# A change to a kernel

A Trainium2 kernel in Tile for eight cores. Each change is traced through the code before it is run; then its result is given, and at the end why.

## The inputs

From the reference program:

~~~python
kernel_name = 'mk_adj_preln_d4_adj_r2_1638ee'
~~~

The reference program's inputs, by name, type and shape, before any split over the cores:

~~~text
x: bfloat16 [3327, 64]
adj: bfloat16 [3327, 3327]
L0_gnn_W1: bfloat16 [64, 64]
L0_gnn_wih1: bfloat16 [192, 64]
L0_gnn_whh1: bfloat16 [192, 64]
L0_gnn_bih1: bfloat16 [192]
L0_gnn_bhh1: bfloat16 [192]
L0_gnn_W2: bfloat16 [64, 64]
L0_gnn_wih2: bfloat16 [192, 64]
L0_gnn_whh2: bfloat16 [192, 64]
L0_gnn_bih2: bfloat16 [192]
L0_gnn_bhh2: bfloat16 [192]
L1_gnn_W: bfloat16 [64, 64]
L1_gnn_att_self: bfloat16 [8, 8]
L1_gnn_att_neigh: bfloat16 [8, 8]
L1_gnn_bias: bfloat16 [8, 8]
L2_gnn_W0: bfloat16 [64, 64]
L2_gnn_b0: bfloat16 [64]
L2_gnn_W1: bfloat16 [64, 64]
L2_gnn_b1: bfloat16 [64]
L2_gnn_W2: bfloat16 [64, 64]
L2_gnn_b2: bfloat16 [64]
L3_gnn_weight: bfloat16 [64, 64]
L3_gnn_bias: bfloat16 [64]
~~~

## The kernel

This version passes the check below.

~~~python
import contextlib
import numpy as np
import ml_dtypes
import concourse.bass as bass
import concourse.tile as tile
from concourse import mybir
from concourse.expressions_rust import smin
F32 = mybir.dt.float32
BF = mybir.dt.bfloat16
U16 = mybir.dt.uint16
U32 = mybir.dt.uint32
I32 = mybir.dt.int32
ALU = mybir.AluOpType
ACTF = mybir.ActivationFunctionType
AX = mybir.AxisListType
ET = mybir.EngineType
N, D = 3327, 64
P, T, RK = 104, 4, 8
ROWS = P * T
HR = ROWS // 2
NT = RK * T
SLOTS = RK * ROWS
BASE = [ROWS * r for r in range(7)] + [N - ROWS]
KC, RM = 4, 32
ZROW = 4096
GAP = 1e-5
EPS = 1e-5
RS_A = 0.375 ** 0.2
RS_MAGIC = float(round(0x5F375A86 + np.log2(RS_A) * 2.0 ** 23))
RS_1 = -10.0 * RS_A ** 2 / 3.0
RS_0 = 5.0 * RS_A ** 4
def input_shard_spec():
    return {}
def _consts():
    i = np.arange(P)
    parts = {}
    cols = []
    def add(name, a):
        full = np.zeros((128, a.shape[1]), np.float32)
        full[: a.shape[0]] = a
        parts[name] = (sum(c.shape[1] for c in cols), a.shape[1])
        cols.append(full)
    later = (i[:, None] > i[None, :]).astype(np.float32)
    add("ident", np.eye(128))
    add("rank1", 128.0 * np.eye(P) - later)
    onehot = np.zeros((P, 63))
    onehot[:, 31] = 1.0
    add("onehot", onehot)
    k = np.arange(128)
    tile_of = np.where(k % 32 < RK, T * (k % 32) + k // 32, -1)
    add("latert", -(tile_of[:, None] > np.arange(NT)[None, :]).astype(np.float32))
    add("prefix", 1.0 - later - np.eye(P))
    add("ones", np.ones((128, 128)))
    add("iota1", np.tile(np.arange(1, RM + 1)[None, :], (P, 1)))
    add("block", (np.arange(64)[:, None] // 8 == np.arange(8)[None, :]).astype(np.float32))
    add("dup", (i[:, None] != P - 1).astype(np.float32))
    pack = np.concatenate(cols, 1).astype(ml_dtypes.bfloat16)
    return pack, parts
def kernel(tc, ins, outs):
    nc = tc.nc
    pid = nc.sync.partition_id()
    base = smin(pid * ROWS, N - ROWS)
    out = outs[0]
    x, adj = ins["x"], ins["adj"]
    pack_np, parts = _consts()
    pack_d = nc.inline_tensor(pack_np, name="cpack")
    feats_d = nc.dram_tensor("feats_d", [ZROW + 1, 72], BF)
    V, A, G, PE, SP = nc.vector, nc.scalar, nc.gpsimd, nc.tensor, nc.sync
    with contextlib.ExitStack() as es:
        cst = es.enter_context(tc.sbuf_pool(name="cst", bufs=1))
        big = es.enter_context(tc.sbuf_pool(name="big", bufs=1))
        wk = es.enter_context(tc.sbuf_pool(name="wk", bufs=2))
        pT = es.enter_context(tc.psum_pool(name="pT", bufs=2))
        pU = es.enter_context(tc.psum_pool(name="pU", bufs=2))
        pG = es.enter_context(tc.psum_pool(name="pG", bufs=2))
        pS = es.enter_context(tc.psum_pool(name="pS", bufs=2))
        ev0 = big.tile([P, RK, T * D], BF, name="ev0")
        evh = {(s, h): big.tile([P, RK, 2 * D], BF, name=f"ev{s}{h}") for s in ("h1", "h3", "ya", "yb", "h4", "x4") for h in range(2)}
        fview = feats_d[0:SLOTS, :].rearrange("(r t p) f -> p r t f", r=RK, t=T, p=P)
        cc = es.enter_context(tc.collective(
            replica_groups=[list(range(RK))],
            shared_outs=[ev0[:]] + [e[:] for e in evh.values()] + [feats_d[:, :]], sems=15))
        es.enter_context(tc.manual_schedule(engines={ET.PE, ET.Activation, ET.DVE, ET.Pool, ET.SP}))
        sem_i = [0]
        def send(dst, src, pat):
            s = cc.sems[sem_i[0]]
            sem_i[0] += 1
            inc = cc.remote_dma_broadcast_einops(dst, src, remote_sem=s, repeat=pat)
            return (s, inc, dst)
        def arrive(tok):
            cc.wait_inc(tok[0], tok[1], acquire=[tok[2]])
        def weave(ga, gb, lag=1):
            for _ in range(lag):
                next(ga, None)
            live = [ga, gb]
            while live:
                for g in list(live):
                    try:
                        next(g)
                    except StopIteration:
                        live.remove(g)
        def with_bg(g, *bs):
            for _ in g:
                for b in bs:
                    next(b, None)
                yield
        def run(g):
            for _ in g:
                pass
        x_loc = cst.tile([P, T, D], BF, name="x_loc")
        cp = cst.tile([128, pack_np.shape[1]], BF, name="cp")
        rows = big.tile([P, T, N + 1], BF, name="rows")
        adj_loc = adj[bass.ds(base, ROWS), :].rearrange("(t p) j -> p t j", p=P)
        r27 = cst.tile([P, T, P], BF, name="r27")
        wg, wihr, whhr, wh = {}, {}, {}, {}
        def load(ap, shape, nm, eng=SP):
            w = cst.tile(shape, BF, name=nm)
            eng.dma_start(out=w[:], in_=ap)
            return w
        def load_gru(l, eng):
            wihr[l] = load(ins[f"L0_gnn_wih{l}"][:, :].rearrange("(g p) f -> p g f", p=64), [64, 3, 64], f"wih{l}", eng)
            whhr[l] = load(ins[f"L0_gnn_whh{l}"][:, :].rearrange("(g p) f -> p g f", p=64), [64, 3, 64], f"whh{l}", eng)
        def load_gru_w(l, eng):
            wg[l] = load(ins[f"L0_gnn_W{l}"][:, :], [64, 64], f"wg{l}", eng)
        def load_gru_b(l, eng):
            bih, bhh = ins[f"L0_gnn_bih{l}"], ins[f"L0_gnn_bhh{l}"]
            eng.dma_start(out=wh[l][64:65, 64:256], in_=bih[:].rearrange("(o d) -> o d", o=1))
            eng.dma_start(out=wh[l][65:66, 64:192], in_=bhh[0:128].rearrange("(o d) -> o d", o=1))
            eng.dma_start(out=wh[l][65:66, 0:64], in_=bhh[128:192].rearrange("(o d) -> o d", o=1))
        A.dma_start(out=cp[:], in_=pack_d[:, :])
        load_gru(1, A)
        SP.dma_start(out=x_loc[:], in_=x[bass.ds(base, ROWS), :].rearrange("(t p) f -> p t f", p=P))
        for t in range(2):
            SP.dma_start(out=rows[:, t, 0:N], in_=adj_loc[:, t, :])
        V.memset(r27[:, :, P - 1:P], 0.0)
        warm = cst.tile([128, 416], BF, name="warm")
        V.memset(warm[:], 0.0)
        zrow = cst.tile([1, 72], BF, name="zrow")
        V.memset(zrow[:], 0.0)
        wact = cst.tile([P, 1], F32, name="wact")
        A.activation(wact[:], warm[0:P, 0:1], ACTF.Tanh)
        for l in (1, 2):
            wh[l] = cst.tile([66, 256], BF, name=f"wh{l}")
            V.memset(wh[l][:], 0.0)
        load_gru_w(1, A)
        load_gru_b(1, A)
        def C(name, k=P):
            o, w = parts[name]
            return cp[0:k, o:o + w]
        ident = C("ident")[:, 0:P]
        id64 = C("ident", 64)[:, 0:64]
        ones1 = C("ones")[0:1, 0:P]
        nbias = cst.tile([P, 1], F32, name="nbias")
        V.memset(nbias[:], -3584.0)
        hTs = [cst.tile([66, HR], BF, name=f"hT{k}") for k in range(2)]
        for k in range(2):
            V.memset(hTs[k][64:66, :], 1.0)
        keys = [big.tile([P, SLOTS, 2], U16, name=f"keys{k}") for k in range(2)]
        for k in range(2):
            V.memset(keys[k][:, 2911:2912, 1], 0)
        def key_iota(k):
            G.iota(keys[k][:, 0:2912, 0], pattern=[[1, 2912]], base=0, channel_multiplier=0)
            G.iota(keys[k][:, 2912:3328, 0], pattern=[[1, 416]], base=2912, channel_multiplier=0)
        key_iota(0)
        key_iota(1)
        def ln_gen(xin, outb, nm, h=2):
            st = wk.tile([P, h, 6], F32, name=f"{nm}_st")
            for t in range(h):
                V.bn_stats(st[:, t, :], xin[:, t, :])
            mv = wk.tile([P, h, 2], F32, name=f"{nm}_mv")
            for t in range(h):
                V.bn_aggr(mv[:, t, :], st[:, t, :])
            yield
            ve = wk.tile([P, h], F32, name=f"{nm}_ve")
            V.tensor_scalar(out=ve[:], in0=mv[:, :, 1], scalar1=EPS, scalar2=None, op0=ALU.add)
            d = wk.tile([P, h, D], F32, name=f"{nm}_d")
            V.tensor_tensor(out=d[:], in0=xin, in1=mv[:, :, 0:1].to_broadcast([P, h, D]), op=ALU.subtract)
            y0 = wk.tile([P, h], F32, name=f"{nm}_y0")
            V.tensor_scalar(out=y0[:].bitcast(I32), in0=ve[:].bitcast(I32), scalar1=-0.5, scalar2=RS_MAGIC,
                            op0=ALU.mult, op1=ALU.add)
            yield
            s = wk.tile([P, h], F32, name=f"{nm}_s")
            V.tensor_tensor(out=s[:], in0=y0[:], in1=y0[:], op=ALU.mult)
            yield
            w = wk.tile([P, h], F32, name=f"{nm}_w")
            V.tensor_tensor(out=w[:], in0=s[:], in1=ve[:], op=ALU.mult)
            yield
            q = wk.tile([P, h], F32, name=f"{nm}_q")
            V.scalar_tensor_tensor(out=q[:], in0=w[:], scalar=RS_1, in1=w[:], op0=ALU.add, op1=ALU.mult)
            yield
            y = wk.tile([P, h], F32, name=f"{nm}_y")
            V.scalar_tensor_tensor(out=y[:], in0=q[:], scalar=RS_0, in1=y0[:], op0=ALU.add, op1=ALU.mult)
            yield
            V.scalar_tensor_tensor(out=outb, in0=d[:], scalar=0.0,
                                   in1=y[:].unsqueeze(2).to_broadcast([P, h, D]), op0=ALU.max, op1=ALU.mult)
        def small(shape, dt=F32):
            return pS.tile(shape, dt, name="small")
        def tps(shape):
            return pT.tile(shape, BF, name="trp")
        def upsum(h):
            return pU.tile([128, HR], F32, name="ups")
        ATILES = [4 * r + t for r in range(RK) for t in (0, 1)]
        BTILES = [4 * r + t for r in range(RK) for t in (2, 3)]
        def hop_mm(ps, H, M, h, tiles, first, last):
            for q, jt in enumerate(tiles):
                hf = q % 2
                PE.matmul(ps[hf * 64:hf * 64 + 64, :], H(jt), M[:, jt, h * HR:(h + 1) * HR],
                          start=first and q < 2, stop=last and q >= len(tiles) - 2, skip_group_check=True)
        def halves(s):
            def H(jt):
                r, t = divmod(jt, T)
                return evh[s, t // 2][:, r, (t % 2) * D:(t % 2 + 1) * D]
            return H
        def hop(H, M, mid=None, fill=None):
            pa, pb = upsum(0), upsum(1)
            hop_mm(pa, H, M, 0, ATILES, True, False)
            hop_mm(pb, H, M, 1, ATILES, True, False)
            hop_mm(pa, H, M, 0, BTILES, False, True)
            ua = usb(0, pa)
            hop_mm(pb, H, M, 1, BTILES[:10], False, False)
            if mid:
                mid(ua)
            hop_mm(pb, H, M, 1, BTILES[10:], False, True)
            ub = usb(1, pb)
            return ua, ub
        def evac(dst, src, eng):
            if eng == 0:
                V.tensor_copy(out=dst, in_=src)
            else:
                A.copy(out=dst, in_=src)
        def tr_local(h, hl, eng=1, early=False):
            ps = pG.tile([64, HR], BF, name="pg") if early else small([64, HR], BF)
            for t in range(2):
                PE.transpose(ps[:, t * P:(t + 1) * P], hl[:, t * D:(t + 1) * D], ident)
            evac(hTs[h][0:64, :], ps[:], eng)
            return hTs[h]
        def usb(h, ps, eng=1):
            u = wk.tile([128, HR], BF, name=f"u_sb{h}")
            evac(u[:], ps[:], eng)
            return u
        h0l = cst.tile([P, T, D], BF, name="h0l")
        g_ln0 = ln_gen(x_loc[:], h0l[:], "ln0", T)
        run(g_ln0)
        V.memset(rows[:, 2, 0:1], 0.0)
        tok0 = send(ev0[:], h0l[:].rearrange("p t f -> p (t f)"), "R p f -> S p R f")
        arrive(tok0)
        for t in range(2, T):
            SP.dma_start(out=rows[:, t, 0:N], in_=adj_loc[:, t, :])
        load_gru(2, SP)
        load_gru_w(2, SP)
        load_gru_b(2, SP)
        wa = load(ins["L1_gnn_W"][:, :], [64, 64], "wa")
        atts = cst.tile([64, 2], BF, name="atts")
        SP.dma_start(out=atts[:, 0:1], in_=ins["L1_gnn_att_self"][:, :].rearrange("h (d o) -> (h d) o", o=1))
        SP.dma_start(out=atts[:, 1:2], in_=ins["L1_gnn_att_neigh"][:, :].rearrange("h (d o) -> (h d) o", o=1))
        wl2 = [load(ins[f"L2_gnn_W{k}"][:, :], [64, 64], f"wl2_{k}") for k in range(3)]
        w3 = cst.tile([128, 64], BF, name="w3")
        SP.dma_start(out=w3[0:64, :], in_=ins["L3_gnn_weight"][:, :])
        SP.dma_start(out=w3[64:128, :], in_=ins["L3_gnn_weight"][:, :])
        brow = cst.tile([1, 5, 64], BF, name="brow")
        SP.dma_start(out=brow[:, 0, :], in_=ins["L1_gnn_bias"][:, :].rearrange("(o h) d -> o (h d)", o=1))
        for k in range(3):
            SP.dma_start(out=brow[:, 1 + k, :], in_=ins[f"L2_gnn_b{k}"][:].rearrange("(o d) -> o d", o=1))
        SP.dma_start(out=brow[:, 4, :], in_=ins["L3_gnn_bias"][:].rearrange("(o d) -> o d", o=1))
        SP.dma_start(out=feats_d[ZROW:ZROW + 1, :], in_=zrow[:])
        def H0(jt):
            r, t = divmod(jt, T)
            return ev0[:, r, t * D:(t + 1) * D]
        Wc, W2s, wTs = {}, [], {}
        def prep_gru(l):
            ps = small([64, 8, 64], BF)
            for g in range(3):
                PE.transpose(ps[:, g, :], wihr[l][:, g, :], id64)
                PE.transpose(ps[:, 3 + g, :], whhr[l][:, g, :], id64)
            for k in range(2):
                PE.transpose(ps[:, 6 + k, :], wg[l][:], id64)
            wT = wk.tile([64, 8, 64], BF, name="wT")
            A.copy(out=wT[:], in_=ps[:])
            A.copy(out=wh[l][0:64, 64:192], in_=wT[:, 3:5, :].rearrange("p g f -> p (g f)"))
            A.copy(out=wh[l][0:64, 0:64], in_=wT[:, 5, :])
            wTs[l] = wT
        def prep_gru_mm(l):
            wT = wTs[l]
            pw = small([128, 192])
            PE.matmul(pw[:], wT[:, 6:8, :].rearrange("p g f -> p (g f)"),
                      wT[:, 0:3, :].rearrange("p g f -> p (g f)"), start=True, stop=True)
            Wc[l] = cst.tile([128, 192], BF, name=f"Wc{l}")
            A.copy(out=Wc[l][:], in_=pw[:])
        W3s = cst.tile([128, 64], BF, name="W3s")
        Wf = cst.tile([64, 80], BF, name="Wf")
        grhs = cst.tile([64, 80], BF, name="grhs")
        def prep_att():
            attf = cst.tile([64, 2], F32, name="attf")
            V.tensor_copy(out=attf[:], in_=atts[:])
            V.tensor_copy(out=grhs[:, 0:64], in_=id64)
            V.tensor_scalar(out=grhs[:, 64:72], in0=C("block", 64), scalar1=attf[:, 1:2], scalar2=None, op0=ALU.mult)
            V.tensor_scalar(out=grhs[:, 72:80], in0=C("block", 64), scalar1=attf[:, 0:1], scalar2=None, op0=ALU.mult)
        def prep_rest():
            for k in range(3):
                ps = small([128, 64], BF)
                for hf in range(2):
                    PE.transpose(ps[hf * 64:hf * 64 + 64, :], wl2[k][:], id64)
                w = cst.tile([128, 64], BF, name=f"W2s{k}")
                A.copy(out=w[:], in_=ps[:])
                W2s.append(w)
            A.mul(W3s[:], w3[:], float(2.0 ** 27))
            ps = small([64, 64], BF)
            PE.transpose(ps[:], wa[:], id64)
            waT = wk.tile([64, 64], BF, name="waT")
            A.copy(out=waT[:], in_=ps[:])
            pw = small([64, 80])
            PE.matmul(pw[:], waT[:], grhs[:], start=True, stop=True)
            A.copy(out=Wf[:], in_=pw[:])
        adjT = big.tile([P, NT, ROWS], BF, name="adjT")
        def copy27(ti, eng):
            evac(r27[:, ti, 0:P - 1], rows[:, ti, 2808:2911], eng)
        def transposes(ti, plan, groups=range(4)):
            for g in groups:
                ps = tps([P, 8, P]) if g % 2 == 0 else small([P, 8, P], BF)
                for q in range(8):
                    r, t = divmod(8 * g + q, T)
                    s = BASE[r] + t * P
                    PE.transpose(ps[:, q, :], r27[:, ti, :] if 8 * g + q == 27 else rows[:, ti, s:s + P], ident)
                evac(adjT[:, 8 * g:8 * g + 8, ti * P:(ti + 1) * P], ps[:], plan[g])
        def dummy(n):
            ps = small([128, 416])
            for _ in range(n):
                PE.matmul(ps[:], warm[:, 0:128], warm[:], start=True, stop=True, skip_group_check=True)
        def hop1(ps, ti):
            o = (ti % 2) * P
            for jt in range(NT):
                hf = jt % 2
                PE.matmul(ps[hf * 64:hf * 64 + 64, o:o + P], H0(jt), adjT[:, jt, ti * P:(ti + 1) * P],
                          start=jt < 2 and ti % 2 == 0, stop=jt >= NT - 2 and ti % 2 == 1, skip_group_check=True)
        Vk = cst.tile([P, T, 8], F32, name="Vk")
        def key_copy(t, eng):
            kt = keys[t % 2]
            if eng is A:
                A.copy(out=kt[:, 0:2911, 1], in_=rows[:, t, 0:2911].bitcast(U16))
                A.copy(out=kt[:, 2912:3328, 1], in_=rows[:, t, 2911:3327].bitcast(U16))
            else:
                eng.tensor_copy(out=kt[:, 0:2911, 1], in_=rows[:, t, 0:2911].bitcast(U16))
                eng.tensor_copy(out=kt[:, 2912:3328, 1], in_=rows[:, t, 2911:3327].bitcast(U16))
        def top(t):
            V.max(out=Vk[:, t, :], in_=keys[t % 2][:].rearrange("p j b -> p (j b)").bitcast(F32))
        def gru_h(l, hT):
            pg = pG.tile([P, 2, 256], F32, name="pg")
            for t in range(2):
                PE.matmul(pg[:, t, :], hT[:, t * P:(t + 1) * P], wh[l][:], start=t == 0, stop=False, skip_group_check=True)
            return pg
        def gru_gen(l, h, u, pg, hl, o):
            for t in range(2):
                PE.matmul(pg[:, t, 64:256], u[:, t * P:(t + 1) * P], Wc[l][:], start=False, stop=t == 1, skip_group_check=True)
            tr = wk.tile([P, 2, D], F32, name=f"tr{h}")
            A.activation(tr[:], pg[:, :, 64:128], ACTF.Tanh, scale=0.5)
            tz = wk.tile([P, 2, D], F32, name=f"tz{h}")
            A.activation(tz[:], pg[:, :, 128:192], ACTF.Tanh, scale=0.5)
            yield
            t1 = wk.tile([P, 2, D], F32, name=f"t1{h}")
            V.scalar_tensor_tensor(out=t1[:], in0=tr[:], scalar=1.0, in1=pg[:, :, 0:64], op0=ALU.add, op1=ALU.mult)
            yield
            t2 = wk.tile([P, 2, D], F32, name=f"t2{h}")
            V.scalar_tensor_tensor(out=t2[:], in0=t1[:], scalar=0.5, in1=pg[:, :, 192:256], op0=ALU.mult, op1=ALU.add)
            n_ = wk.tile([P, 2, D], F32, name=f"n{h}")
            A.activation(n_[:], t2[:], ACTF.Tanh)
            z = wk.tile([P, 2, D], F32, name=f"z{h}")
            G.tensor_scalar(out=z[:], in0=tz[:], scalar1=0.5, scalar2=0.5, op0=ALU.mult, op1=ALU.add)
            om = wk.tile([P, 2, D], F32, name=f"om{h}")
            G.tensor_scalar(out=om[:], in0=tz[:], scalar1=-0.5, scalar2=0.5, op0=ALU.mult, op1=ALU.add)
            zh = wk.tile([P, 2, D], F32, name=f"zh{h}")
            G.tensor_tensor(out=zh[:], in0=z[:], in1=hl.rearrange("p (t f) -> p t f", t=2), op=ALU.mult)
            yield
            c = wk.tile([P, 2, D], F32, name=f"c{h}")
            V.tensor_tensor(out=c[:], in0=om[:], in1=n_[:], op=ALU.mult)
            yield
            V.tensor_tensor(out=o, in0=c[:], in1=zh[:], op=ALU.add)
            yield
        h1l = [cst.tile([P, 2 * D], BF, name=f"h1l{h}") for h in range(2)]
        tokh1 = [None, None]
        def gru1_gen(h, ps, pg):
            o = wk.tile([P, 2, D], F32, name=f"o{h}")
            yield from gru_gen(1, h, ps, pg, h0l[:].rearrange("p t f -> p (t f)")[:, h * 128:(h + 1) * 128], o[:])
            V.tensor_scalar(out=h1l[h][:], in0=o[:].rearrange("p t f -> p (t f)"), scalar1=0.0, scalar2=None, op0=ALU.max)
            tokh1[h] = send(evh["h1", h][:], h1l[h][:], "R p f -> S p R f")
        w3T = big.tile([P, NT, ROWS], BF, name="w3T")
        masked, cnt = set(), []
        def build_m(r):
            if r not in masked:
                masked.add(r)
                V.tensor_scalar(out=w3T[:, 4 * r:4 * r + 4, :], in0=adjT[:, 4 * r:4 * r + 4, :], scalar1=0.0, scalar2=128.0,
                                op0=ALU.not_equal, op1=ALU.mult)
        def count_gen():
            pc = pT.tile([128, ROWS], F32, name="trp")
            for r in range(RK):
                for t in range(T):
                    PE.matmul(pc[32 * t:32 * t + 32, :], C("onehot")[:, 31 - r:63 - r], w3T[:, 4 * r + t, :],
                              start=r == 0, stop=r == RK - 1, skip_group_check=True)
                if r % 2:
                    yield
            cs = cst.tile([128, ROWS], BF, name="cnt")
            A.copy(out=cs[:], in_=pc[:])
            cnt.append(cs)
        def w3_steps():
            for jt in range(NT - 1, -1, -1):
                acc = pT.tile([P, ROWS], F32, name="trp")
                PE.matmul(acc[:], C("latert", 128)[:, jt:jt + 1].to_broadcast([128, P]), cnt[0][:], start=True, stop=False, skip_group_check=True)
                PE.matmul(acc[:], C("rank1"), w3T[:, jt, :], start=False, stop=True, skip_group_check=True)
                dst = w3T[:, jt, :].bitcast(U16)
                if w3_eng[0] == "V" or (w3_eng[0] == "X" and jt % 2 == 0):
                    V.tensor_scalar(out=dst, in0=acc[:], scalar1=-3584.0, scalar2=0.0, op0=ALU.add, op1=ALU.max)
                else:
                    A.activation(dst, acc[:], ACTF.Relu, bias=nbias[:])
                yield
        w3_eng = ["A"]
        w3_it = w3_steps()
        def U(n, eng="A"):
            w3_eng[0] = eng
            for _ in range(n):
                next(w3_it, None)
        dummy(10)
        prep_gru(1)
        dummy(6)
        prep_gru_mm(1)
        dummy(4)
        psA, psB = upsum(0), upsum(1)
        h0f = h0l[:].rearrange("p t f -> p (t f)")
        copy27(0, 0)
        transposes(0, (0, 0, 0, 0), range(2))
        key_copy(0, A)
        hT = [tr_local(h, h0f[:, h * 128:(h + 1) * 128], 0, True) for h in range(2)]
        transposes(0, (0, 0, 0, 0), range(2, 4))
        pg1 = [gru_h(1, hT[h]) for h in range(2)]
        copy27(1, 0)
        transposes(1, (0, 1, 0, 1))
        key_copy(1, G)
        top(0)
        dummy(4)
        hop1(psA, 0)
        hop1(psA, 1)
        copy27(2, 1)
        uA = usb(0, psA)
        transposes(2, (1, 1, 1, 1), range(2))
        gA = gru1_gen(0, uA, pg1[0])
        next(gA)
        copy27(3, 1)
        transposes(2, (1, 1, 1, 1), range(2, 4))
        key_copy(2, G)
        top(1)
        transposes(3, (1, 1, 1, 1), range(2))
        hop1(psB, 2)
        transposes(3, (1, 1, 1, 1), range(2, 4))
        top(2)
        key_copy(3, G)
        hop1(psB, 3)
        uB = usb(1, psB)
        dummy(1)
        gB = gru1_gen(1, uB, pg1[1])
        next(gB)
        prep_gru(2)
        prep_gru_mm(2)
        build_m(7)
        prep_att()
        next(gB)
        next(gA)
        prep_rest()
        def dgen(n):
            while True:
                dummy(n)
                yield
        weave(gA, with_bg(gB, dgen(1)), 0)
        for h in range(2):
            arrive(tokh1[h])
        hT = [tr_local(h, h1l[h][:]) for h in range(2)]
        top(3)
        pg2 = [gru_h(2, hT[h]) for h in range(2)]
        w2T = big.tile([P, NT, ROWS], BF, name="rows")
        def build_w2(g, eng):
            a = adjT[:, 4 * g:4 * g + 4, :]
            if eng is A:
                A.activation(w2T[:, 4 * g:4 * g + 4, :], a, ACTF.Square)
            else:
                V.tensor_tensor(out=w2T[:, 4 * g:4 * g + 4, :], in0=a, in1=a, op=ALU.mult)
        def build_w2p(jt):
            G.tensor_tensor(out=w2T[:, jt, :], in0=adjT[:, jt, :], in1=adjT[:, jt, :], op=ALU.mult)
        x1 = cst.tile([P, T, D], F32, name="x1")
        ah = cst.tile([P, T, 16], BF, name="ah")
        fl = cst.tile([P, T, 72], BF, name="fl")
        tokf = [None, None]
        pfs = [None, None]
        def gru2_gen(h, ps, pg):
            o = wk.tile([P, 2, D], F32, name=f"o{h}")
            sl = slice(2 * h, 2 * h + 2)
            yield from gru_gen(2, h, ps, pg, h1l[h][:], o[:])
            V.scalar_tensor_tensor(out=x1[:, sl, :], in0=o[:], scalar=0.0, in1=x_loc[:, sl, :], op0=ALU.max, op1=ALU.add)
            yield
            h2l = wk.tile([P, 2, D], BF, name=f"h2l{h}")
            yield from ln_gen(x1[:, sl, :], h2l[:], f"ln{h}")
            yield
            hT = tr_local(h, h2l[:].rearrange("p t f -> p (t f)"))
            yield
            pf = small([P, 2, 80])
            for t in range(2):
                PE.matmul(pf[:, t, :], hT[0:64, t * P:(t + 1) * P], Wf[:], start=t == 0, stop=t == 1, skip_group_check=True)
            evac(fl[:, sl, :], pf[:, :, 0:72], h)
            tokf[h] = send(fview[:, :, sl, :], fl[:, sl, :], "R p t f -> S p R t f")
            pfs[h] = pf
        for jt in range(12, 19):
            build_w2p(jt)
        for g in range(3):
            build_w2(g, A)
        dummy(6)
        for r in range(6, -1, -1):
            build_m(r)
        Vb = Vk[:].rearrange("p t k -> p (t k)").bitcast(BF).rearrange("p (t k b) -> p t k b", t=T, b=2)[:, :, :, 1]
        Su = Vk[:].rearrange("p t k -> p (t k)").bitcast(U16).rearrange("p (t k b) -> p t k b", t=T, b=2)[:, :, :, 0]
        gapv = cst.tile([P, T], F32, name="gapv")
        multib = cst.tile([P, T], BF, name="multib")
        I0 = cst.tile([P, T], U32, name="I0")
        hi = cst.tile([P, T, KC], BF, name="hi")
        lo = cst.tile([P, T, KC], BF, name="lo")
        Im = cst.tile([128, 1], U32, name="Im")
        CT = cst.tile([RM, T, P], BF, name="CT")
        Mr = cst.tile([RM, KC], F32, name="Mr")
        Cm = cst.tile([P, T, RM], BF, name="Cm")
        def cand_gen():
            V.tensor_tensor(out=gapv[:], in0=Vb[:, :, 0], in1=Vb[:, :, 1], op=ALU.subtract)
            V.tensor_copy(out=hi[:], in_=Su[:, :, 0:KC])
            yield
            V.tensor_scalar(out=multib[:], in0=gapv[:], scalar1=GAP, scalar2=None, op0=ALU.is_le)
            V.tensor_tensor(out=lo[:], in0=Su[:, :, 0:KC], in1=hi[:], op=ALU.subtract)
            yield
            V.scalar_tensor_tensor(out=I0[:], in0=multib[:], scalar=float(ZROW), in1=Su[:, :, 0], op0=ALU.mult, op1=ALU.max)
            pp = small([P, T])
            for t in range(T):
                PE.matmul(pp[:, t:t + 1], C("prefix"), multib[:, t:t + 1], start=t == 0, stop=False, skip_group_check=True)
                for tp in range(t):
                    PE.matmul(pp[:, t:t + 1], C("ones")[:, 0:P], multib[:, tp:tp + 1], start=False, stop=t == T - 1 and tp == t - 1, skip_group_check=True)
            yield
            yield
            pos1 = wk.tile([P, T], BF, name="pos1")
            V.scalar_tensor_tensor(out=pos1[:], in0=pp[:], scalar=1.0, in1=multib[:], op0=ALU.add, op1=ALU.mult)
            yield
            V.tensor_tensor(out=Cm[:], in0=C("iota1").unsqueeze(1).to_broadcast([P, T, RM]),
                            in1=pos1[:].unsqueeze(2).to_broadcast([P, T, RM]), op=ALU.is_equal)
            yield
            pi = small([128, 1])
            for k in range(KC):
                for t in range(T):
                    sl = pi[k * RM:(k + 1) * RM, :]
                    PE.matmul(sl, Cm[:, t, :], hi[:, t, k:k + 1], start=t == 0, stop=False, skip_group_check=True)
                    PE.matmul(sl, Cm[:, t, :], lo[:, t, k:k + 1], start=False, stop=t == T - 1, skip_group_check=True)
            pc = small([RM, T, P], BF)
            for t in range(T):
                PE.transpose(pc[:, t, :], Cm[:, t, :], ident)
            yield
            yield
            V.tensor_copy(out=Im[:], in_=pi[:])
            A.copy(out=CT[:], in_=pc[:])
            yield
            pv = small([RM, KC])
            for t in range(T):
                PE.matmul(pv[:], Cm[:, t, :], Vb[:, t, 0:KC], start=t == 0, stop=t == T - 1)
            yield
            yield
            V.tensor_scalar(out=Mr[:], in0=pv[:], scalar1=-1.0, scalar2=1e10, op0=ALU.add, op1=ALU.mult)
        def gather(dst, idx):
            G.indirect_dma_start(out=dst, out_offset=None, in_=feats_d[:, :],
                                 in_offset=bass.IndirectOffsetOnAxis(ap=idx, axis=0))
        g0 = cst.tile([P, T, 72], BF, name="g0")
        gm = cst.tile([128, 72], BF, name="gm")
        def bgen(k):
            while True:
                U(1)
                for _ in range(k):
                    yield
        gens = [None, None]
        def mid2(ua):
            gens[0] = gru2_gen(0, ua, pg2[0])
            next(gens[0])
        _, ub = hop(halves("h1"), adjT, mid2)
        def sq_gen():
            for _ in range(4):
                yield
            for jt in range(19, 24):
                build_w2p(jt)
                yield
        def unit_gen():
            yield
            yield
            yield from count_gen()
            for _ in range(2):
                yield
                U(1)
        def few(n, k):
            for _ in range(n):
                U(1)
                for _ in range(k):
                    yield
        cg, sg = cand_gen(), sq_gen()
        weave(gens[0], with_bg(gru2_gen(1, ub, pg2[1]), cg, sg, unit_gen()), 0)
        run(cg)
        run(sg)
        for h in range(2):
            V.tensor_copy(out=ah[:, 2 * h:2 * h + 2, 0:8], in_=pfs[h][:, :, 72:80])
            V.tensor_tensor(out=ah[:, 2 * h:2 * h + 2, 8:16], in0=pfs[h][:, :, 72:80], in1=ah[:, 2 * h:2 * h + 2, 0:8], op=ALU.subtract)
        for h in range(2):
            arrive(tokf[h])
        gather(gm[:], Im[:])
        for t in range(T):
            gather(g0[:, t, :], I0[:, t:t + 1])
        U(1, "V")
        pr = small([RM, 8])
        for t in range(T):
            PE.matmul(pr[:], Cm[:, t, :], ah[:, t, 0:8], start=t == 0, stop=False, skip_group_check=True)
            PE.matmul(pr[:], Cm[:, t, :], ah[:, t, 8:16], start=False, stop=t == T - 1, skip_group_check=True)
        ar = wk.tile([RM, 8], F32, name="ar")
        A.copy(out=ar[:], in_=pr[:])
        U(2, "V")
        build_w2(6, A)
        U(3, "V")
        build_w2(7, A)
        U(2, "V")
        fm = pU.tile([RM, KC, 72], F32, name="ups")
        for k in range(KC):
            PE.matmul(fm[:, k, :], C("ident", 128)[:, k * RM:(k + 1) * RM], gm[:], start=k == 0, stop=k == KC - 1, skip_group_check=True)
        U(1)
        sc = wk.tile([RM, KC, 8], F32, name="sc")
        V.tensor_tensor(out=sc[:], in0=fm[:, :, 64:72], in1=ar[:].unsqueeze(1).to_broadcast([RM, KC, 8]), op=ALU.add)
        s2 = wk.tile([RM, KC, 8], F32, name="s2")
        V.scalar_tensor_tensor(out=s2[:], in0=sc[:], scalar=0.2, in1=sc[:], op0=ALU.mult, op1=ALU.max)
        s3 = wk.tile([RM, KC, 8], F32, name="s3")
        V.tensor_tensor(out=s3[:], in0=s2[:], in1=Mr[:].unsqueeze(2).to_broadcast([RM, KC, 8]), op=ALU.add)
        mx = wk.tile([RM, 8], F32, name="mx")
        V.tensor_reduce(out=mx[:], in_=s3[:].rearrange("r k h -> r h k"), op=ALU.max, axis=AX.X)
        s4 = wk.tile([RM, KC, 8], F32, name="s4")
        V.tensor_tensor(out=s4[:], in0=s3[:], in1=mx[:].unsqueeze(1).to_broadcast([RM, KC, 8]), op=ALU.subtract)
        ex = wk.tile([RM, KC, 8], F32, name="ex")
        A.activation(ex[:], s4[:], ACTF.Exp)
        U(1)
        yk = wk.tile([RM, KC, D], F32, name="yk")
        V.tensor_tensor(out=yk[:].rearrange("r k (h d) -> r k h d", h=8), in0=fm[:, :, 0:64].rearrange("r k (h d) -> r k h d", h=8),
                        in1=ex[:].unsqueeze(3).to_broadcast([RM, KC, 8, 8]), op=ALU.mult)
        zz = wk.tile([RM, 8], F32, name="zz")
        V.tensor_reduce(out=zz[:], in_=ex[:].rearrange("r k h -> r h k"), op=ALU.add, axis=AX.X)
        ys = wk.tile([RM, D], F32, name="ys")
        V.tensor_reduce(out=ys[:], in_=yk[:].rearrange("r k c -> r c k"), op=ALU.add, axis=AX.X)
        rz = wk.tile([RM, 8], F32, name="rz")
        V.reciprocal(rz[:], zz[:])
        yr = wk.tile([RM, D], BF, name="yr")
        V.tensor_tensor(out=yr[:].rearrange("r (h d) -> r h d", h=8), in0=ys[:].rearrange("r (h d) -> r h d", h=8),
                        in1=rz[:].unsqueeze(2).to_broadcast([RM, 8, 8]), op=ALU.mult)
        x2 = cst.tile([P, T, D], F32, name="x2")
        tokh3 = [None, None]
        def gat_gen(h):
            sl = slice(2 * h, 2 * h + 2)
            po = pG.tile([P, 2, 256], F32, name="pg")
            for t in range(2):
                PE.matmul(po[:, t, 0:D], ones1, brow[:, 0, :], start=t == 0, stop=False, skip_group_check=True)
            for t in range(2):
                PE.matmul(po[:, t, 0:D], CT[:, 2 * h + t, :], yr[:], start=False, stop=t == 1, skip_group_check=True)
            y = wk.tile([P, 2, D], F32, name=f"gy{h}")
            V.tensor_tensor(out=y[:], in0=po[:, :, 0:D], in1=g0[:, sl, 0:D], op=ALU.add)
            yield
            V.scalar_tensor_tensor(out=x2[:, sl, :], in0=y[:], scalar=0.0, in1=x1[:, sl, :], op0=ALU.max, op1=ALU.add)
            yield
            h3l = wk.tile([P, 2, D], BF, name=f"h3l{h}")
            yield from ln_gen(x2[:, sl, :], h3l[:], f"ln{h}")
            tokh3[h] = send(evh["h3", h][:], h3l[:].rearrange("p t f -> p (t f)"), "R p f -> S p R f")
        weave(gat_gen(0), with_bg(gat_gen(1), few(9, 1)), 0)
        dummy(3)
        for h in range(2):
            arrive(tokh3[h])
        x3 = cst.tile([P, T, D], F32, name="x3")
        def bias_mm(bias_k):
            po = pG.tile([P, 2, 256], F32, name="pg")
            for t in range(2):
                PE.matmul(po[:, t, 0:D], ones1, brow[:, bias_k, :], start=t == 0, stop=False, skip_group_check=True)
            return po
        def rowmm(po, u, W):
            for t in range(2):
                PE.matmul(po[:, t, 0:D], u[:, t * P:(t + 1) * P], W, start=False, stop=t == 1, skip_group_check=True)
        toks = [None, None]
        def l2_gen(h, po, u, k):
            rowmm(po, u, W2s[k][:])
            yield
            sl = slice(2 * h, 2 * h + 2)
            if k < 2:
                yl = wk.tile([P, 2, D], BF, name=f"yl{h}")
                evac(yl[:], po[:, :, 0:D], h)
                toks[h] = send(evh["ya" if k == 0 else "yb", h][:], yl[:].rearrange("p t f -> p (t f)"), "R p f -> S p R f")
            else:
                V.tensor_tensor(out=x3[:, sl, :], in0=po[:, :, 0:D], in1=x2[:, sl, :], op=ALU.add)
                yield
                h4l = wk.tile([P, 2, D], BF, name=f"h4l{h}")
                yield from ln_gen(x3[:, sl, :], h4l[:], f"ln{h}")
                toks[h] = send(evh["h4", h][:], h4l[:].rearrange("p t f -> p (t f)"), "R p f -> S p R f")
        def start(gen, *a):
            def mid(ua):
                gens[0] = gen(0, pos2[0], ua, *a)
                next(gens[0])
            return mid
        for k in range(3):
            pos2 = [bias_mm(1 + k) for _ in range(2)]
            _, ub = hop(halves(("h3", "ya", "yb")[k]), w2T, start(l2_gen, k))
            if k < 2:
                U(1)
            weave(gens[0], with_bg(l2_gen(1, pos2[1], ub, k), few(9, 1)) if k == 2 else l2_gen(1, pos2[1], ub, k), 1)
            for h in range(2):
                arrive(toks[h])
            if k < 2:
                U(1, "V")
            dummy(3)
        U(32, "X")
        def l3_gen(h, po, u):
            rowmm(po, u, W3s[:])
            yield
            sl = slice(2 * h, 2 * h + 2)
            x4 = wk.tile([P, 2, D], BF, name=f"x4{h}")
            V.tensor_tensor(out=x4[:], in0=po[:, :, 0:D], in1=x3[:, sl, :], op=ALU.add)
            toks[h] = send(evh["x4", h][:], x4[:].rearrange("p t f -> p (t f)"), "R p f -> S p R f")
        pos2 = [bias_mm(4) for _ in range(2)]
        _, ub = hop(halves("h4"), w3T, start(l3_gen))
        weave(gens[0], l3_gen(1, pos2[1], ub), 1)
        for h in range(2):
            arrive(toks[h])
            E = evh["x4", h]
            ob = out[0:2912, :].rearrange("(r t p) f -> p r t f", r=7, t=T)
            for t in range(2):
                (SP if t == 0 else A).dma_start(out=ob[:, :, 2 * h + t, :], in_=E[:, 0:7, t * D:(t + 1) * D])
            o7 = N - ROWS + 2 * h * P
            if h == 0:
                SP.dma_start(out=out[o7 + 1:o7 + P, :], in_=E[1:P, 7, 0:D])
                A.dma_start(out=out[o7 + P:o7 + 2 * P, :], in_=E[:, 7, D:2 * D])
            else:
                SP.dma_start(out=out[o7:o7 + 2 * P, :].rearrange("(t p) f -> p t f", t=2), in_=E[:, 7, :].rearrange("p (t f) -> p t f", t=2))
~~~

## The check

Each version is built for the chip and then run in the instruction-level simulator with its race detector on. The run must end, and the outputs must be finite and agree with the reference within bounds. A version can fail by a data race, a semaphore race, a deadlock, NaN or inf, wrong values, a read of memory that it has not written, or a refusal by the build. The simulator fills memory that was never written with NaN and refuses most reads of bytes that still belong to an earlier tile. Tile gives a tile its slot at its first write; tiles of one tag take their slots in the order in which the code first writes them, while other ready work may be reordered; a deadlock over slots is found when the kernel is built. The race detector takes semaphore waits and drains, with what follows from them, as order. Queue order serves between TensorE's matmuls and transposes, except in the row-tile case below; on another engine it does not order a compute instruction's write after an earlier compute instruction's read, whatever the distance. It also counts as data races, when nothing orders them, two engines on one PSUM bank and 32-partition quadrant, reads included; two matmuls from different row tiles of one tiling mode into one bank and quadrant; and two Pool instructions in which different Q7 cores both read or both write the same 16 partitions, the cores being counted from each operand's start partition. A wait on an engine's compute instruction covers its earlier compute instructions. Most reads of SBUF or PSUM bytes last written under another tensor's name are refused, padding included.

## Change 1, to the kernel above

~~~diff
--- before.py
+++ after.py
@@ -522,6 +522,8 @@
         CT = cst.tile([RM, T, P], BF, name="CT")
         Mr = cst.tile([RM, KC], F32, name="Mr")
         Cm = cst.tile([P, T, RM], BF, name="Cm")
+        crowd = cst.tile([P, T + 1], BF, name="crowd")
+        flag = cst.tile([1, 1], I32, name="flag")
         def cand_gen():
             V.tensor_tensor(out=gapv[:], in0=Vb[:, :, 0], in1=Vb[:, :, 1], op=ALU.subtract)
             V.tensor_copy(out=hi[:], in_=Su[:, :, 0:KC])
@@ -563,9 +565,106 @@
             yield
             yield
             V.tensor_scalar(out=Mr[:], in0=pv[:], scalar1=-1.0, scalar2=1e10, op0=ALU.add, op1=ALU.mult)
+        def flag_gen():
+            d5 = wk.tile([P, T], F32, name="d5")
+            V.tensor_tensor(out=d5[:], in0=Vb[:, :, 0], in1=Vb[:, :, KC], op=ALU.subtract)
+            V.memset(crowd[:, T:T + 1], 0.0)
+            yield
+            V.tensor_tensor(out=d5[:], in0=d5[:], in1=Vb[:, :, 0], op=ALU.min)
+            sqf = wk.tile([64, 16], F32, name="sqf")
+            V.tensor_tensor(out=sqf[:], in0=Wf[:, 64:80], in1=Wf[:, 64:80], op=ALU.mult)
+            yield
+            V.tensor_scalar(out=crowd[:, 0:T], in0=d5[:], scalar1=GAP, scalar2=64.0, op0=ALU.is_le, op1=ALU.mult)
+            fro = wk.tile([64, 1], F32, name="fro")
+            V.tensor_reduce(out=fro[:], in_=sqf[:], op=ALU.add, axis=AX.X)
+            yield
+            V.tensor_scalar(out=crowd[0:64, T:T + 1], in0=fro[:], scalar1=1e4, scalar2=64.0, op0=ALU.is_gt, op1=ALU.mult)
+            yield
+            pn = small([1, 1])
+            for t in range(T + 1):
+                PE.matmul(pn[:], C("ones")[:, 0:1], crowd[:, t:t + 1], start=t == 0, stop=False, skip_group_check=True)
+            for t in range(T):
+                PE.matmul(pn[:], C("ones")[:, 0:1], multib[:, t:t + 1], start=False, stop=t == T - 1, skip_group_check=True)
+            yield
+            yield
+            V.tensor_scalar(out=flag[:], in0=pn[:], scalar1=RM + 0.5, scalar2=None, op0=ALU.is_gt)
         def gather(dst, idx):
             G.indirect_dma_start(out=dst, out_offset=None, in_=feats_d[:, :],
                                  in_offset=bass.IndirectOffsetOnAxis(ap=idx, axis=0))
+        def split3(src, n, nm):
+            parts3 = big.tile([P, 3, n], BF, name=f"{nm}_p3")
+            rest = src
+            for k in range(3):
+                V.tensor_copy(out=parts3[:, k, :], in_=rest)
+                if k < 2:
+                    r_ = big.tile([P, n], F32, name=f"{nm}_r")
+                    V.tensor_tensor(out=r_[:], in0=rest, in1=parts3[:, k, :], op=ALU.subtract)
+                    rest = r_[:]
+            return parts3
+        def dense_attention():
+            kt = [big.tile([P, 2 * SLOTS], BF, name=f"keys{k}") for k in range(2)]
+            both = kt[0][:].bitcast(F32).rearrange("p (a t i) -> p a t i", a=2, t=T)
+            sb, mb = both[:, 0], both[:, 1]
+            eb = kt[1][:, 0:1664].rearrange("p (t i) -> p t i", t=T)
+            fb = kt[1][:, 1664:3968].rearrange("p (r t f) -> p r t f", r=RK, t=T)
+            a_bc = kt[1][:, 3968:4800].bitcast(F32)
+            mx_ = kt[1][:, 4800:5632].bitcast(F32)
+            m_bc = kt[1][:, 5632:6464].bitcast(F32)
+            for r in range(RK):
+                SP.dma_start(out=fb[:, r], in_=feats_d[r * ROWS:(r + 1) * ROWS, :].rearrange("(t p) f -> p t f", p=P))
+            dupf = wk.tile([P, 1], F32, name="dupf")
+            V.tensor_scalar(out=dupf[:], in0=C("dup"), scalar1=-1.0, scalar2=1e30, op0=ALU.add, op1=ALU.mult)
+            bcol = big.tile([P, RK, T, 8], F32, name="bcol")
+            V.tensor_copy(out=bcol[:], in_=fb[:, :, :, 64:72])
+            V.memset(CT[:], 0.0)
+            def scores(r, h):
+                V.tensor_scalar(out=mb, in0=adjT[:, 4 * r:4 * r + 4, :], scalar1=-1.0, scalar2=1e10, op0=ALU.add, op1=ALU.mult)
+                if r == 6:
+                    V.tensor_scalar(out=mb[:, 3, :], in0=mb[:, 3, :], scalar1=dupf[:], scalar2=None, op0=ALU.add)
+                for t in range(T):
+                    V.tensor_scalar(out=sb[:, t, :], in0=a_bc, scalar1=bcol[:, r, t, h:h + 1], scalar2=None, op0=ALU.add)
+                V.scalar_tensor_tensor(out=sb, in0=sb, scalar=0.2, in1=sb, op0=ALU.mult, op1=ALU.max)
+                V.tensor_tensor(out=sb, in0=sb, in1=mb, op=ALU.add)
+            def spread(cols, n):
+                ps = pU.tile([P, T, P], F32, name="ups")
+                for t in range(T):
+                    for k in range(n):
+                        dg = wk.tile([P, P], BF, name="dg")
+                        V.tensor_tensor(out=dg[:], in0=ident, in1=cols[:, t, k:k + 1].to_broadcast([P, P]), op=ALU.mult)
+                        PE.matmul(ps[:, t, :], C("ones")[:, 0:P], dg[:], start=t == 0 and k == 0, stop=t == T - 1 and k == n - 1, skip_group_check=True)
+                return ps
+            for h in range(8):
+                pa = spread(ah[:].rearrange("p t (k h) -> p t k h", k=2)[:, :, :, h], 2)
+                V.tensor_copy(out=a_bc, in_=pa[:].rearrange("p t i -> p (t i)"))
+                V.memset(mx_, -3e38)
+                for r in range(RK):
+                    scores(r, h)
+                    for t in range(T):
+                        V.tensor_tensor(out=mx_, in0=mx_, in1=sb[:, t, :], op=ALU.max)
+                p3 = split3(mx_, ROWS, "mxs")
+                pm = pU.tile([P, T, P], F32, name="ups")
+                for t in range(T):
+                    for k in range(3):
+                        PE.matmul(pm[:, t, :], p3[:, k, t * P:(t + 1) * P], ident, start=t == 0 and k == 0, stop=t == T - 1 and k == 2, skip_group_check=True)
+                rm = wk.tile([P, T], F32, name="rm")
+                V.tensor_reduce(out=rm[:], in_=pm[:], op=ALU.max, axis=AX.X)
+                m3 = split3(rm[:], T, "rms")
+                pb = spread(m3[:].rearrange("p k t -> p t k"), 3)
+                V.tensor_copy(out=m_bc, in_=pb[:].rearrange("p t i -> p (t i)"))
+                po = pU.tile([P, T, 16], F32, name="ups")
+                for r in range(RK):
+                    scores(r, h)
+                    V.tensor_tensor(out=sb, in0=sb, in1=m_bc.unsqueeze(1).to_broadcast([P, T, ROWS]), op=ALU.subtract)
+                    A.activation(eb, sb, ACTF.Exp)
+                    for tj in range(T):
+                        for t in range(T):
+                            first, last = r == 0 and tj == 0 and t == 0, r == RK - 1 and tj == T - 1 and t == T - 1
+                            e = eb[:, tj, t * P:(t + 1) * P]
+                            PE.matmul(po[:, t, 0:8], e, fb[:, r, tj, 8 * h:8 * h + 8], start=first, stop=False, skip_group_check=True)
+                            PE.matmul(po[:, t, 8:9], e, C("ones")[:, 0:1], start=False, stop=last, skip_group_check=True)
+                rs = wk.tile([P, T, 1], F32, name="rs")
+                V.reciprocal(rs[:], po[:, :, 8:9])
+                V.tensor_tensor(out=g0[:, :, 8 * h:8 * h + 8], in0=po[:, :, 0:8], in1=rs[:].to_broadcast([P, T, 8]), op=ALU.mult)
         g0 = cst.tile([P, T, 72], BF, name="g0")
         gm = cst.tile([128, 72], BF, name="gm")
         def bgen(k):
@@ -596,7 +695,10 @@
                 U(1)
                 for _ in range(k):
                     yield
-        cg, sg = cand_gen(), sq_gen()
+        def cand_flag():
+            yield from cand_gen()
+            yield from flag_gen()
+        cg, sg = cand_flag(), sq_gen()
         weave(gens[0], with_bg(gru2_gen(1, ub, pg2[1]), cg, sg, unit_gen()), 0)
         run(cg)
         run(sg)
@@ -608,6 +710,8 @@
         gather(gm[:], Im[:])
         for t in range(T):
             gather(g0[:, t, :], I0[:, t:t + 1])
+        with tc.If(nc.values_load(flag[0:1, 0:1], min_val=0, max_val=1) > 0):
+            dense_attention()
         U(1, "V")
         pr = small([RM, 8])
         for t in range(T):
~~~

### Trace

1. Hunks in order.
   - New `cst` tiles: `crowd` [104,5] BF and `flag` [1,1] I32.
   - `flag_gen`: `wk` tiles `d5`, `sqf`, `fro`; one PSUM tile `pn = small([1, 1])` of tag "small" in `pS` (bufs=2); it writes `crowd` and `flag`.
   - `split3`: `big` tiles `{nm}_p3` and `{nm}_r` (bufs=1).
   - `dense_attention`: new tiles under the names `keys0` and `keys1`, `bcol` in `big`, several "ups" tiles in `pU`, and writes to `CT` and `g0`.
   - `cand_flag` chains `flag_gen` behind `cand_gen`.
   - A `tc.If` on `flag` after the gathers.

2. Operands of `flag_gen`. `crowd[:, T:T + 1]` gets a memset on all 104 rows. Columns 0:T are written by the `is_le` instruction, and rows 0:64 of column T again from `fro`. `Wf` is written in `prep_rest` and `multib` in `cand_gen`, both earlier. `Vb[:, :, KC]` is index 4 of 8. So every byte that the `pn` matmuls read is written first, and nine [104,1] by [104,1] products form one accumulation group. The operands are sound.

3. When is `pn` first written, relative to the other "small" tiles? The weave has to be counted.
   - Yields of `gru2_gen`: five from `gru_gen` (after `tz`, `t1`, `zh`, `c`, the final add), one after `x1` (6), six from `ln_gen` (7 to 12), one after it (13), one after `tr_local` (14). `pf = small([P, 2, 80])` lies in resume 15.
   - `gens[0]` took one resume in `mid2`, so in round r of the weave it runs resume r+1. Its `pf` comes in round 14.
   - The second generator runs resume r in round r, so its `pf` comes in round 15. There it ends, and `with_bg` gives `cg` no step in that round.
   - `cg` therefore gets exactly 14 steps inside the weave.

4. The `cg` steps. `cand_gen` yields after `hi` (1), `lo` (2), `pp` (3, 4), `pos1` (5), `Cm` (6), `pi`/`pc` (7, 8), `Im`/`CT` (9), `pv` (10, 11). Step 12 writes `Mr` and then goes on into `flag_gen`, to its first yield (`d5`, memset). Step 13 does the min and `sqf`; step 14 does `crowd[:, 0:T]` and `fro`. What remains goes to `run(cg)` after the weave: `crowd[0:64, T:T + 1]`, then `pn`, then the `flag` write. Before the change `cg` was exhausted at step 12, before either `pf` was written.

5. Are both `pf` tiles still live at `run(cg)`? `pfs[h] = pf` keeps each, and the later readers are `V.tensor_copy(out=ah[...], in_=pfs[h][:, :, 72:80])` and the subtract after it. Both are written after `run(cg)` and `run(sg)`. `pS` has `bufs=2`, so pf of half 0 and pf of half 1 hold both slots of tag "small". The tiles before them (two `tr_local` tiles, `pv` and so on) have been released by then. `sq_gen` runs only Pool work and `count_gen` uses `pT`, so neither alters this count.

6. Following the cycle:
   - The first matmul into `pn` needs a "small" slot, and the oldest is pf of half 0.
   - That slot is released only after the `ah` copy and subtract of half 0 on VectorE.
   - On VectorE the `flag` instruction, `V.tensor_scalar(out=flag[:], in0=pn[:], ...)`, is written before these `ah` instructions, and `manual_schedule` names `ET.DVE` and `ET.PE`, so the written order is kept. The Trainium skill gives the VectorE queue as strict FIFO.
   - `flag` needs `pn`; `pn` needs `ah`; `ah` stands behind `flag`. The cycle is closed, with no timing in it.

7. A second question, in `split3`: does `{nm}_r` need two slots? For nm="mxs", k=0 writes r_ number 0 in the one slot and sets `rest = r_[:]`. For k=1, `parts3[:, 1, :]` is copied from it, then `r_ = big.tile(...)` is a new tile of the same tag, and `V.tensor_tensor(out=r_[:], in0=rest, ...)` writes it while reading number 0. With `bufs=1` the write needs the slot of number 0, whose release depends on all its accessors, this very instruction among them. The instruction waits on itself. It is built inside the If whether or not the branch is taken at run time, so this is another build-time deadlock; "rms_r" repeats it.

8. Views in `dense_attention`. `kt[0]` is 6656 BF = 3328 F32 = 2 x 4 x 416, which fits `both`. In `kt[1]` the pieces end at 1664, 3968 (8x4x72 = 2304), 4800, 5632 and 6464, all within 6656. `mx_` has a memset, `a_bc` and `m_bc` a copy, `fb` eight DMAs, `mb` and `sb` a write before each read. The old `keys` tiles are last read by `top(2)` and `top(3)`, well before, so their slots come free.

9. "ups" in `pU` (bufs=2): each of `pa`, `pm`, `pb` is 4x104x4 = 1664 bytes, inside one 2 KiB bank. `po` is live only together with what follows once it is read. Per head the order is pa, pm, pb, po, and each is consumed before the tile two later is written. `pm` uses BF operands on both sides. This part closes.

10. Space: `keys0` and `keys1` reuse their slots, and the new `big` tiles add about 2496 + 1664 + 1024 bytes and a little more. The large tiles (`rows`, `adjT`, `w3T`, `keys`, `ev0`, `evh`) come to about 132 KiB of roughly 208 KiB usable, so growth is small against the remainder. How `values_load` behaves under the manual schedule is not printed.

11. Weighing. The cycle through `pn`, pf of half 0 and `flag` stands first in written order and holds on every schedule that keeps VectorE's order. The self-wait in `split3` is independent of it and certain by the slot rule. Both are waits over slots that the build would find. No legality fault or unwritten read was found ahead of them. The forecast is a deadlock reported at build.

Verdict before the run: it deadlocks (chance of passing: 4 in 100).

### Result

The version deadlocked.

~~~text
concourse.bass_interp.DeadlockException: Deadlock detected!
Tile small_1075 (needed by I-1076, InstMatmult from kernel.py::585) is waiting for a slot of tag 'small' (without tag= or offset=, a tile's tag is its name) of pool 'pS' (bufs=2); all of that tag's slots are held by small_1057, small_1069.
If the tiles on a line above must be live at the same time, raise bufs= for their tag or give some of them another tag.
Core 0, ins I-1077, InstMatmult from kernel.py::585 deadlocked waiting for instruction I-1076, InstMatmult from kernel.py::585 to start in instruction I-1077
Core 0, ins I-1078, InstMatmult from kernel.py::585 deadlocked waiting for instruction I-1077, InstMatmult from kernel.py::585 to start in instruction I-1078
Core 0, ins I-1081, InstMatmult from kernel.py::587 deadlocked waiting for instruction I-1080, InstMatmult from kernel.py::585 to start in instruction I-1081
Core 0, ins I-1082, InstMatmult from kernel.py::587 deadlocked waiting for instruction I-1081, InstMatmult from kernel.py::587 to start in instruction I-1082
Core 0, ins I-1083, InstMatmult from kernel.py::587 deadlocked waiting for instruction I-1082, InstMatmult from kernel.py::587 to start in instruction I-1083
Core 0, ins I-1085, InstTensorScalarPtr from kernel.py::590 deadlocked waiting for instruction I-1084, InstMatmult from kernel.py::587 to complete in instruction I-1085
Core 0, ins I-1086, InstTensorCopy from kernel.py::706 deadlocked waiting for instruction I-1085, InstTensorScalarPtr
~~~

## Trying a fix

Step 6 found this cycle: `small_1075` is `pn`, `small_1057` and `small_1069` are the `pf` tiles, and I-1085 (`flag`) stands before the `ah` copy at line 706. `pn` needs a slot already drained: tag "pg". Step 7's self-wait in `split3` needs one tag per remainder.

~~~diff
--- before.py
+++ after.py
@@ -581,5 +581,5 @@
             V.tensor_scalar(out=crowd[0:64, T:T + 1], in0=fro[:], scalar1=1e4, scalar2=64.0, op0=ALU.is_gt, op1=ALU.mult)
             yield
-            pn = small([1, 1])
+            pn = pG.tile([1, 1], F32, name="pg")
             for t in range(T + 1):
                 PE.matmul(pn[:], C("ones")[:, 0:1], crowd[:, t:t + 1], start=t == 0, stop=False, skip_group_check=True)
@@ -598,5 +598,5 @@
                 V.tensor_copy(out=parts3[:, k, :], in_=rest)
                 if k < 2:
-                    r_ = big.tile([P, n], F32, name=f"{nm}_r")
+                    r_ = big.tile([P, n], F32, name=f"{nm}_r{k}")
                     V.tensor_tensor(out=r_[:], in0=rest, in1=parts3[:, k, :], op=ALU.subtract)
                     rest = r_[:]
~~~

Both `pg2` tiles have their last readers in `gru_gen`, written before `run(cg)`, so `pn` waits on nothing behind `flag`, and `gat_gen` takes the tag only after `flag` has read it. PSUM does not grow; the second remainder tiles add 1664 bytes and a little padding per partition. What remains uncertain is `values_load` and the large `tc.If` body under the manual schedule, which the first fault kept out of sight. Chance of passing: 72 in 100.

The patched version passed the check.

The run confirms that the patched version builds and agrees with the reference in the simulator; it was not run on a chip. The patch cures the cycle and gives up no part of the change, and by the code `pn` could as well use "ups", whose tiles `pa` and `pb` `usb` has copied out. The run did not test the `r_` hunk alone, and it does not show whether any core entered `dense_attention`.

## Why change 1 failed

The rule is in the message: a tile waits while all slots of its tag are held. It closes a cycle when the last reader of every holder stands behind the new tile's reader on an engine that keeps its written order, as `manual_schedule` makes DVE do here. Before the change, `cand_gen` was exhausted at step 12, so its last "small" tile came before either `pf`, and after the second `pf` nothing asked for that tag until `pr`, after the `ah` reads.

On a chip. The build stops while the instructions are being ordered, so no program exists and nothing reaches a chip.

The trace in hindsight. The forecast was right. Steps 3 to 6 decided it and hold: the 14 `cg` steps, `pf` in rounds 14 and 15, then `pn` against two held slots. The message's numbers, I-1076 to I-1084, fit the nine matmuls of step 2.

Step 7's second fault follows from the slot rule, but no run showed it: the message stops at `pn`, and the patched version mends both places at once. Step 10 rightly left `values_load` open; that it builds under the manual schedule is settled only by the patched version.

To carry over. When a generator that writes a tile of a shared PSUM tag is appended to a woven one, count the rounds to see which tiles of that tag are live at its first write, and whether their last readers stand, on an in-order engine, behind the new tile's reader or anything else that waits for the new tile.
